# A change to a kernel

A Trainium2 kernel in raw Bass. Each change is traced through the code before it is run; then its result is given, and at the end why.

## The inputs

From the reference program:

~~~python
kernel_name = 'mk_sandwich_d1_jaxref_r4_64e541'
~~~

The reference program's inputs, by name, type and shape:

~~~text
L0_attn_x: float32 [2, 2048, 256]
L0_attn_Wq: float32 [256, 256]
L0_attn_Wk: float32 [256, 256]
L0_attn_Wv: float32 [256, 256]
L0_attn_Wo: float32 [256, 256]
L0_attn_q_norm_w: float32 [16]
L0_attn_k_norm_w: float32 [16]
L0_ffn_w1_w: float32 [1024, 256]
L0_ffn_w1_s: float32 [1024]
L0_ffn_w2_w: float32 [1024, 256]
L0_ffn_w2_s: float32 [1024]
L0_ffn_h1_w: float32 [1024, 1024]
L0_ffn_h1_s: float32 [1024]
L0_ffn_h2_w: float32 [1024, 1024]
L0_ffn_h2_s: float32 [1024]
L0_ffn_w3_w: float32 [256, 1024]
L0_ffn_w3_s: float32 [256]
~~~

## The kernel

This version passes the check below. Parts that the changes do not touch are left out, as marked.

~~~python
from contextlib import ExitStack
import numpy as np
import concourse.bass as bass
from concourse import mybir
F32 = mybir.dt.float32
F32R = mybir.dt.float32r
I32 = mybir.dt.int32
ALU = mybir.AluOpType
ACT = mybir.ActivationFunctionType
AX = mybir.AxisListType
P = 128
B, T, D = 2, 2048, 256
H, HD = 16, 16
HID = 1024
NT = B * T // P
TPB = T // P
DC = D // P
HC = HID // P
QH = 4
NU = B * H // QH
QW = 512
NQT = T // QW
KPQ = QW // P
ROWS = 4 * HD + 1
# ... lines 25 to 29 left out
NG = NT // TG
# ... lines 31 to 36 left out
class Arena:
    def __init__(self, nc, start):
        self.nc, self.at = nc, start
    def __call__(self, name, shape, dt=F32):
        t = self.nc.alloc_sbuf_tensor_at(name, shape, dt, offset=self.at)
        self.at += -(-4 * int(np.prod(shape[1:])) // 32) * 32
        return t
def at(it, per, n):
    return it * per + n
# ... lines 46 to 48 left out
def wait_apart(eng, passed, sem, value):
    eng.wait_ge(sem, value)
    eng.sem_inc(passed, 1)
class Chain:
    def __init__(self, eng, passed, sem, base=0):
        self.eng, self.passed, self.sem, self.base, self.n = eng, passed, sem, base, 0
    def __call__(self, ins):
        self.n += 1
        ins.then_inc(self.sem, 1)
        wait_apart(self.eng, self.passed, self.sem, self.base + self.n)
def ahead(it, j):
    return (it + j // TG, j % TG)
def peeled(eng, n, body):
    body(0, True, False)
    with eng.Fori(1, n - 1) as it:
        body(it, False, False)
    body(n - 1, False, True)
def score_banks():
    out = []
    for qt in reversed(range(NQT)):
        banks, k0 = [], KPQ * qt
        for h in range(QH):
            banks.append(([(k0, h, 0, 512, 0)], [0]))
        for h in range(QH):
            banks.append(([(k0 + 1, h, 128, 384, 0), (k0 + 3, h, 384, 128, 384)], [0, 384]))
        for h in range(0, QH, 2):
            banks.append(([(k0 + 2, h, 256, 256, 0), (k0 + 2, h + 1, 256, 256, 256)], [0, 256]))
        for kb in reversed(range(k0)):
            for h in range(QH):
                banks.append(([(kb, h, 0, 512, 0)], []))
        out.append((qt, banks))
    return out
def score_groups():
    pairs = {3: 2, 2: 3, 1: 1, 0: 2}
    groups = []
    for qt, banks in score_banks():
        n = pairs[qt]
# ... lines 86 to 88 left out
        for i, c in enumerate(cuts):
            groups.append((qt, banks[at_:at_ + c], i == len(cuts) - 1))
            at_ += c
# ... lines 92 to 98 stand in the diff
FIRST = {}
for _i, (_qt, _banks, _) in enumerate(GROUPS):
    for _items, _ in _banks:
        FIRST.setdefault(_items[0][0] // KPQ, _i)
LAST = {qt: i for i, (qt, _, ends) in enumerate(GROUPS) if ends}
def build(nc, x, wq, wk, wv, wo, qw, kw, cos, sin, wffn, w1s, w2s, h1s, h2s, w3s, out):
    def dram(name, shape):
# ... lines 106 to 111 stand in the diff
    with ExitStack() as top:
        g = Shared()
        g.passed = top.enter_context(nc.semaphore("passed"))
        g.kq_in = [top.enter_context(nc.semaphore(f"kq_in{i}")) for i in range(NQT)]
        arena = Arena(nc, -(-nc.sbuf_base // 32) * 32)
        g.ident = arena("ident", [P, P])
# ... lines 118 to 120 left out
        weights_at = arena.at
        work_at = weights_at + W_KEPT * W_CHUNK * 4
        g.Wr = Arena(nc, weights_at)("Wr", [P, W_CHUNKS, W_CHUNK], F32R)
        g.Wf = Arena(nc, weights_at)("Wf", [P, W_CHUNKS, W_CHUNK])
        work = Arena(nc, work_at)
# ... lines 126 to 141 stand in the diff
            return ctx.enter_context(nc.psum_tensor(name, shape, F32))
        def sem(name):
            return ctx.enter_context(nc.semaphore(name))
        X = low("X", [P, NT, D])
        shift = low("shift", [B * H, T])
        W = s_("W", [P, DC, 3 * D])
        C = s_("C", [P, TPB, HD // 2])
        S = s_("S", [P, TPB, HD // 2])
        nw = s_("nw", [P, 2, HD])
        nw_raw = s_("nw_raw", [P, 2, HD])
        T1 = s_("T1", [P, TPB, 2, HD])
        T2 = s_("T2", [P, TPB, 2, HD])
        stats = s_("stats", [P, NT, 6])
        mv = s_("mv", [P, NT, 2])
        std = s_("std", [P, NT])
        rstd = s_("rstd", [P, NT])
# ... lines 158 to 160 left out
        ms = s_("ms", [P, 2, 2 * H])
        rms = s_("rms", [P, 2, 2 * H])
        ri = s_("ri", [P, 2, 2 * H])
# ... lines 164 to 167 left out
        nmr = s_("nmr", [P, NT])
        w_max = s_("w_max", [P, 2])
        w_prod = s_("w_prod", [P, 1])
        hi = low("hi", [P, 2, 4, 2 * P], F32R)
        lo = low("lo", [P, 2, 4, 2 * P], F32R)
# ... lines 173 to 176 left out
        x_in = [sem(f"x_in{i}") for i in range(4)]
        w_in = sem("w_in")
        tab_in = sem("tab_in")
# ... lines 180 to 186 stand in the diff
        norm_ready = sem("norm_ready")
        var_ready = sem("var_ready")
        std_ready = sem("std_ready")
        xn_ready = sem("xn_ready")
        xt_ready = sem("xt_ready")
        xnT_ready = sem("xnT_ready")
# ... lines 193 to 198 stand in the diff
        rb_ready = sem("rb_ready")
        ri_ready = sem("ri_ready")
        rc_ready = sem("rc_ready")
# ... lines 202 to 207 left out
        with nc.Block() as block:
            @block.sync
            def _(sp):
                for s in range(2):
                    sp.nop().then_inc(parts_out[s], 64)
                for i in range(4):
                    n = NT // 4
                    sp.dma_start(X[:, i * n:(i + 1) * n, :], xv[:, i * n:(i + 1) * n, :]).then_inc(x_in[i], 16)
                    if i == 0:
                        for j, w in enumerate((wq, wk, wv)):
                            sp.dma_start(W[:, :, j * D:(j + 1) * D],
                                         w.rearrange("(c p) n -> p c n", p=P)).then_inc(w_in, 16)
                        sp.dma_start(C[:], cos.rearrange("(t p) d -> p t d", p=P)).then_inc(tab_in, 16)
# ... lines 221 to 226 stand in the diff
                    for s in range(2):
                        for part, (buf, ready) in enumerate(((hi, hi_ready), (lo, lo_ready))):
                            sp.wait_ge(ready, at(it, TG, 2 * s + 2))
                            for qk in range(2):
                                dst = qk_parts[part, qk, it // (NG // B)].rearrange("(c p) t -> p c t", p=P)[
                                    :, :, bass.ds((it % (NG // B)) * TG * P + 2 * s * P, 2 * P)]
                                sp.dma_start(dst, buf[:, s, 2 * qk:2 * qk + 2, :].bitcast(F32)).then_inc(
                                    parts_out[s], 16)
                with sp.Fori(0, NG // B) as it:
# ... lines 236 to 247 stand in the diff
            @block.gpsimd
            def _(pool):
                pool.memset(ident[:], 0.0).then_inc(ident_ready, 1)
                pool.wait_ge(ident_ready, 1)
# ... lines 252 to 259 stand in the diff
                        pool.wait_ge(rb_ready, at(it, TG, j + 1))
                        pool.tensor_tensor(rc[:, s, :], ra[:, s, :], rb[:, s, :], ALU.add).then_inc(rc_ready, 1)
                        pool.wait_ge(rc_ready, at(it, TG, j + 1))
                        pool.wait_ge(ri_ready, at(it, TG, j + 1))
                        wait(pool, tq_ready, at(it, TG, j - 1))
                        pool.tensor_tensor(rd[:, s, :].rearrange("p (g d) -> p g d", d=HD),
                                           rc[:, s, :].rearrange("p (g d) -> p g d", d=HD),
                                           ri[:, s, :].unsqueeze(2).to_broadcast([P, 2 * H, HD]),
                                           ALU.mult).then_inc(rd_ready, 1)
                peeled(pool, NG, body)
            @block.scalar
            def _(act):
                act.wait_ge(var_ready, 1)
                nc.scalar.activation(std[:], mv[:, :, 1], ACT.Sqrt).then_inc(std_ready, 1)
                def put_xn(it, j):
                    s, t = j % 2, it * TG + j
                    wait(act, xt_ready, at(it, TG, j - 1))
                    nc.scalar.activation(xn[:, s, :], X[:, t, :], ACT.Identity, bias=nmr[:, bass.ds(t, 1)],
                                         scale=rstd[:, bass.ds(t, 1)]).then_inc(xn_ready, 1)
# ... lines 279 to 288 left out
                def body(it, first, last):
                    for j in range(TG):
                        s = j % 2
                        if not (last and j >= TG - 2):
                            put_xn(*ahead(it, j + 2))
                        if not (last and j == TG - 1):
                            put_xnT(*ahead(it, j + 1))
                        act.wait_ge(qkv_ready, at(it, TG, j + 1))
# ... lines 297 to 303 stand in the diff
                        wait(act, ri_ready, at(it, TG, j - 1))
                        nc.scalar.activation(rms[:, s, :], ms[:, s, :], ACT.Sqrt).then_inc(rms_ready, 1)
                        if not (first and j < 2):
                            put_hi(*ahead(it, j - 2))
                act.wait_ge(norm_ready, 1)
# ... lines 309 to 311 left out
                peeled(act, NG, body)
                put_hi(NG - 1, TG - 2)
# ... lines 314 to 324 stand in the diff
                    for t in range(i * n, (i + 1) * n):
                        nc.vector.bn_stats(stats[:, t, :], X[:, t, :]).then_inc(dve_step, 1)
                for t in range(NT):
                    if t == 0:
                        dve.wait_ge(dve_step, NT)
                    nc.vector.bn_aggr(mv[:, t, :], stats[:, t, :]).then_inc(dve_step, 1)
# ... lines 331 to 336 stand in the diff
                half = HD // 2
                for qk in range(2):
                    for a in range(2):
                        own = nw[:, qk, a * half:(a + 1) * half].unsqueeze(1).to_broadcast([P, TPB, half])
                        other = nw[:, qk, (1 - a) * half:(2 - a) * half].unsqueeze(1).to_broadcast([P, TPB, half])
                        dst = slice(a * half, (a + 1) * half)
                        step(nc.vector.tensor_tensor(T1[:, :, qk, dst], C[:], own, ALU.mult))
# ... lines 344 to 353 stand in the diff
                step(nc.vector.tensor_scalar(w_prod[:], w_prod[:], float(HD), None, ALU.mult))
                dve.wait_ge(zeros_ready, 1)
                nc.vector.tensor_scalar(shift[:], shift[:], w_prod[0:B * H, 0:1], None,
# ... lines 357 to 364 left out
                def body(it, first, last):
                    for j in range(TG):
                        s = j % 2
                        pos = (it % (NG // B)) * TG + j
                        dve.wait_ge(sq_ready, at(it, TG, j + 1))
                        wait(dve, rms_ready, at(it, TG, j - 1))
                        nc.vector.tensor_reduce(ms[:, s, :], sq[:, s, :].rearrange("p (g d) -> p g d", d=HD),
                                                AX.X, ALU.add).then_inc(reduced, 1)
                        dve.wait_ge(reduced, at(it, TG, j + 1))
                        nc.vector.tensor_scalar(ms[:, s, :], ms[:, s, :], 1.0 / HD, RMS_EPS,
                                                ALU.mult, ALU.add).then_inc(ms_ready, 1)
                        wait(dve, rc_ready, at(it, TG, j - 1))
                        dve.wait_ge(sq_ready, at(it, TG, j + 1))
                        qk4 = p_qk[s][:].rearrange("p (k h d) -> p k h d", k=2, d=HD)
                        ra4 = ra[:, s, :].rearrange("p (k h d) -> p k h d", k=2, d=HD)
                        rb4 = rb[:, s, :].rearrange("p (k h d) -> p k h d", k=2, d=HD)
                        nc.vector.tensor_tensor(ra4, qk4, T1[:, pos].unsqueeze(2).to_broadcast([P, 2, H, HD]),
                                                ALU.mult)
                        for a in range(2):
                            ins = nc.vector.tensor_tensor(
                                rb4[:, :, :, a * half:(a + 1) * half], qk4[:, :, :, (1 - a) * half:(2 - a) * half],
                                T2[:, pos, :, a * half:(a + 1) * half].unsqueeze(2).to_broadcast([P, 2, H, half]),
                                ALU.mult)
                        ins.then_inc(rb_ready, 1)
                        dve.wait_ge(rms_ready, at(it, TG, j + 1))
                        wait(dve, rd_ready, at(it, TG, j - 1))
                        nc.vector.reciprocal(ri[:, s, :], rms[:, s, :]).then_inc(ri_ready, 1)
                        if not (first and j < 2):
                            put_lo(*ahead(it, j - 2))
                peeled(dve, NG, body)
# ... lines 395 to 397 left out
            def _(pe):
                pe.wait_ge(ident_ready, 2)
                def turn_x(it, j):
# ... lines 401 to 403 left out
                    for c in range(DC):
                        ins = pe.transpose(p_tp[s][:, c, :], xn[:, s, c * P:(c + 1) * P], ident[:])
                    ins.then_inc(xt_ready, 1)
                def turn_qk(it, j):
# ... lines 408 to 410 left out
                    for c in range(4):
                        ins = pe.transpose(p_tq[s][:, c, :], rd[:, s, c * P:(c + 1) * P], ident[:])
                    ins.then_inc(tq_ready, 1)
                def body(it, first, last):
                    for j in range(TG):
                        s = j % 2
                        if not (last and j == TG - 1):
                            turn_x(*ahead(it, j + 1))
                        pe.wait_ge(xnT_ready, at(it, TG, j + 1))
                        wait(pe, rb_ready, at(it, TG, j - 1))
                        for c in range(DC):
                            pe.matmul(p_qk[s][:], xnT[:, s, c, :], W[:, c, 0:2 * D], start=(c == 0),
                                      stop=(c == DC - 1))
                        wait(pe, v_ready, at(it, TG, j - 1))
                        for c in range(DC):
                            ins = pe.matmul(p_v[s][:], xnT[:, s, c, :], W[:, c, 2 * D:3 * D], start=(c == 0),
                                            stop=(c == DC - 1))
                        ins.then_inc(qkv_ready, 1)
                        if not (first and j < 2):
                            turn_qk(*ahead(it, j - 2))
# ... lines 431 to 443 left out
def load_shift(sp, neg_max, QT, u, piece, landed):
    src = neg_max.rearrange("(u o h) t -> u o h t", h=QH, o=1)[u, :, :, piece * QW:(piece + 1) * QW]
    sp.dma_start(QT[4 * HD:ROWS, :, piece * QW:(piece + 1) * QW].bitcast(F32), src).then_inc(landed, 16)
def rowmax(nc, g, s_, qk_parts, neg_max):
    QT, KT, ident, passed = g.QT, g.KT, g.ident, g.passed
    with ExitStack() as ctx:
        def sem(name):
            return ctx.enter_context(nc.semaphore(name))
# ... lines 452 to 454 left out
        mx = s_("mx", [P, QH * TPB])
        neg = s_("neg", [QH * TPB, P], F32R)
# ... lines 457 to 466 left out
        NR = QH * TPB
        NLOAD = 8 * NQT * 16
        def unbounded(eng):
            return eng.If(eng.value_load(g.qk_small[0:1, 0:1], min_val=0, max_val=1) == 0)
        with nc.Block() as block:
            @block.sync
            def _(sp):
                with unbounded(sp):
                    for piece in range(NQT):
                        load_quad_piece(sp, qk_parts, QT, KT, 0, piece, loaded)
                    with sp.Fori(0, NU) as u:
                        wait_apart(sp, passed, turned, u + 1)
                        for piece in range(NQT):
                            load_quad_piece(sp, qk_parts, QT, KT, (u + 1) % NU, piece, loaded)
                        wait_apart(sp, passed, neg_ready, u + 1)
                        sp.dma_start(neg_max.rearrange("(u h) (t p) -> u (h t) p", h=QH, p=P)[u],
                                     neg[:].bitcast(F32)).then_inc(neg_out, 16)
                    sp.wait_ge(neg_out, NU * 16)
                    sp.wait_ge(loaded, (NU + 1) * NLOAD)
# ... lines 486 to 493 left out
            def _(pe):
                with unbounded(pe):
                    pe.wait_ge(consts_r, 2)
                    with pe.Fori(0, NU) as u:
                        pe.wait_ge(loaded, at(u, NLOAD, NLOAD))
                        for n in range(NR):
                            h, qb = n // TPB, n % TPB
# ... lines 501 to 503 left out
                            q = QT[0:4 * HD, h, qb * P:(qb + 1) * P]
                            for k0 in range(0, keys - P, QW):
                                k1 = min(k0 + QW, keys - P)
                                pe.matmul(buf[:, k0:k1], q, KT[0:4 * HD, h, k0:k1], start=True, stop=True)
                            pe.matmul(buf[:, keys - P:keys], q, KT[0:4 * HD, h, keys - P:keys], start=True, stop=False)
                            pe.matmul(buf[:, keys - P:keys], ident_r[:], future[:], start=False,
                                      stop=True).then_inc(rows_ready, 1)
                        wait_apart(pe, passed, mx_ready, at(u, NR, NR + 2))
                        pe.transpose(p_s[0][0:NR, 0:P], mx[:], ident[:]).then_inc(turned, 1)
                        pe.wait_ge(neg_ready, u + 1)
            @block.vector
            def _(dve):
                with unbounded(dve):
                    dve.wait_ge(consts, 2)
                    nc.vector.tensor_copy(future[:], future_f[:]).then_inc(consts_r, 1)
                    nc.vector.tensor_copy(ident_r[:], ident[:]).then_inc(consts_r, 1)
                    dve.nop().then_inc(mx_ready, 2)
                    with dve.Fori(0, NU) as u:
                        for n in range(NR):
                            keys = (n % TPB + 1) * P
                            dve.wait_ge(rows_ready, at(u, NR, n + 1))
                            nc.vector.tensor_reduce(mx[:, n:n + 1], p_s[n % 2][:, 0:keys], AX.X,
                                                    ALU.max).then_inc(mx_ready, 1)
# ... lines 527 to 533 stand in the diff
            return ctx.enter_context(nc.semaphore(name))
# ... lines 535 to 546 stand in the diff
        probs_ready = sem("probs_ready")
        masked = sem("masked")
        probs_used = sem("probs_used")
        o_copied = sem("o_copied")
        den_ready = sem("den_ready")
        rden_ready = sem("rden_ready")
        o_ready = sem("o_ready")
        o_out = [sem(f"o_out{i}") for i in range(2)]
        NDMA = 9 * 16
        with nc.Block() as block:
            @block.sync
            def _(sp):
                for s in range(2):
                    sp.nop().then_inc(o_out[s], 64)
# ... lines 561 to 567 stand in the diff
                            wait_apart(sp, passed, scores_ready, at(u, NGR, LAST[piece] + 1))
                            load_quad_piece(sp, qk_parts, QT, KT, u + 1, piece, kq_in[piece])
                            load_shift(sp, neg_max, QT, u + 1, piece, kq_in[piece])
                        if i == 1 and not last:
                            wait_apart(sp, passed, w_step, at(u, 3, 3))
                            sp.dma_start(staged[:], wffn[u + 1]).then_inc(w_in, 16)
                        wait_apart(sp, passed, o_ready, at(u, NQT, i + 1))
                        for h in range(QH):
# ... lines 576 to 582 stand in the diff
                    sp.wait_ge(o_out[s], (NU * NQT // 2 + 1) * 64)
            @block.gpsimd
# ... lines 585 to 591 stand in the diff
                def mask(buf, kinds):
                    b0 = 0
                    while b0 < len(kinds):
# ... lines 595 to 602 left out
                        if tri:
                            ins = nc.gpsimd.affine_select(out=v, in_=v, compare_op=ALU.is_ge, fill=0.0, base=0,
                                                          pattern=[[0, v.shape[1]], [1, P]],
# ... lines 606 to 612 stand in the diff
                            n += 1
                            wait_apart(pool, passed, probs_ready, at(u, NGR, i + 1 + 2))
# ... lines 615 to 628 stand in the diff
                with act.Fori(0, NU) as u:
                    for i, (qt, banks, ends) in enumerate(GROUPS):
                        n = len(banks) * QW
                        act.wait_ge(scores_ready, at(u, NGR, i + 1))
                        act.wait_ge(probs_used, at(u, NGR, i + 1))
                        nc.scalar.activation(probs[i % NPB][:, 0:n], p_s[i % 2][:, 0:n],
                                             ACT.Exp).then_inc(probs_ready, 1)
            @block.tensor
            def _(pe):
                pe.nop().then_inc(probs_used, NPB)
                def scores(u, i):
                    qt, banks, _ = GROUPS[i]
                    for piece in range(NQT):
                        if i == FIRST[piece]:
                            pe.wait_ge(kq_in[piece], at(u, NDMA, NDMA))
                    pe.wait_ge(probs_ready, at(u, NGR, i + 1))
                    for n, (items, _) in enumerate(banks):
                        for kb, h, q0, w, c in items:
                            ins = pe.matmul(p_s[i % 2][:, n * QW + c:n * QW + c + w],
                                            KT[:, h, kb * P:(kb + 1) * P],
                                            QT[:, h, qt * QW + q0:qt * QW + q0 + w],
                                            start=True, stop=True)
                    ins.then_inc(scores_ready, 1)
                def values(u, i):
                    qt, banks, ends = GROUPS[i]
                    order = NQT - 1 - qt
                    if i == 0 or GROUPS[i - 1][0] != qt:
                        pe.wait_ge(o_copied, at(u, NQT, order + 1))
                    if qt == NQT - 1:
                        piece = min(kb for items, _ in banks for kb, *_ in items) // KPQ
                        pe.wait_ge(v_in, at(u, NQT, NQT - piece))
                    pe.wait_ge(probs_ready, at(u, NGR, i + 1 + 2))
                    if HAS_TRI[i]:
                        pe.wait_ge(masked, at(u, NMASK, sum(HAS_TRI[:i + 1])))
                    for n, (items, _) in enumerate(banks):
                        for kb, h, q0, w, c in items:
                            ins = pe.matmul(p_o[order % 2][h * STRIP:(h + 1) * STRIP, q0:q0 + w],
                                            V[:, kb, h, :], probs[i % NPB][:, n * QW + c:n * QW + c + w],
                                            start=(kb == KPQ * qt), stop=(kb == (0 if qt else 3)),
                                            skip_group_check=True)
                    ins.then_inc(probs_used, 1)
                def body(u, first, last):
                    for i in range(NGR):
                        if i + 2 < NGR:
# ... lines 673 to 686 stand in the diff
                def round_weights(u):
                    dve.wait_ge(w_in, at(u, 16, 16))
                    nc.vector.tensor_copy(g.Wr[:, u, :], staged[:]).then_inc(w_step, 1)
# ... lines 690 to 693 left out
                    nc.vector.tensor_reduce(g.w_diff[:, bass.ds(u, 1)], staged[:], AX.X, ALU.max,
                                            apply_absolute_value=True).then_inc(w_step, 1)
                with dve.Fori(0, NU) as u:
                    for i, qt in enumerate(reversed(range(NQT))):
                        dve.wait_ge(probs_used, at(u, NGR, LAST[qt] + 1 + NPB))
                        nc.vector.tensor_copy(o_sb[i % 2][:], p_o[i % 2][:]).then_inc(o_copied, 1)
# ... lines 700 to 709 stand in the diff
    ident, passed = g.ident, g.passed
    N_LATE = W_CHUNKS - W_KEPT
    with ExitStack() as ctx:
        def sem(name):
            return ctx.enter_context(nc.semaphore(name))
        Wo = s_("Wo", [P, DC, D])
        X = s_("X_again", [P, NT, D])
# ... lines 717 to 721 left out
        mv = s_("mv2", [P, 2, TG, 2])
# ... lines 723 to 743 left out
        std_ready = sem("std_m")
# ... lines 745 to 749 left out
        NCH = X2_STEP + TG + TG + 1
        with nc.Block() as block:
            @block.sync
            def _(sp):
                sp.nop().then_inc(stored, 32)
                sp.dma_start(Wo[:], wo.rearrange("(c p) n -> p c n", p=P)).then_inc(wo_in, 16)
                def load(turn):
                    sp.dma_start(at_in[:], attn_t[turn // (NG // B)].rearrange("(c p) t -> p c t", p=P)[
                        :, :, bass.ds((turn % (NG // B)) * QW, QW)]).then_inc(attn_in, 16)
                load(0)
                sp.dma_start(X[:], x.rearrange("(t p) d -> p t d", p=P)).then_inc(x_in, 16)
                for i in range(N_LATE):
                    sp.dma_start(staged[:, i, :], wffn[W_KEPT + i]).then_inc(w_in, 16)
                with sp.Fori(0, NG) as it:
                    wait_apart(sp, passed, y_ready, at(it, TG, TG))
                    load((it + 1) % NG)
                    wait_apart(sp, passed, step_m, at(it, NCH, X2_STEP))
                    sp.dma_start(x2_s.rearrange("(g t) p d -> g p t d", t=TG)[it], x2[:]).then_inc(stored, 16)
                    wait_apart(sp, passed, xfT_ready, at(it, TG, TG))
                    sp.dma_start(xf_t.rearrange("(c p) t -> p c t", p=P)[:, :, bass.ds(it * QW, QW)],
# ... lines 770 to 773 left out
            def _(pe):
                pe.wait_ge(wo_in, 16)
                with pe.Fori(0, NG) as it:
# ... lines 777 to 783 left out
                    for j in range(TG):
                        for c in range(DC):
                            ins = pe.transpose(p_x[j][:, c, :], xf[:, j, c * P:(c + 1) * P], ident[:])
# ... lines 787 to 798 left out
            def _(act):
# ... lines 800 to 802 left out
                with act.Fori(0, NG) as it:
                    for k in range(2):
                        act.wait_ge(var_ready, at(it, 2, k + 1))
                        nc.scalar.activation(sd[:, k], mv[:, k, :, 1], ACT.Sqrt).then_inc(std_ready, 1)
# ... lines 807 to 811 left out
            def _(dve):
                dve.wait_ge(x_in, 16)
                with dve.Fori(0, NG) as it:
                    step = Chain(dve, passed, step_m, at(it, NCH, 0))
# ... lines 816 to 822 left out
                    dve.wait_ge(std_ready, at(it, 2, 1))
# ... lines 824 to 837 left out
                    dve.wait_ge(std_ready, at(it, 2, 2))
# ... lines 839 to 852 left out
def ffn(nc, g, s_, wffn, w1s, w2s, h1s, h2s, w3s, x2_s, xf_t, out):
    passed = g.passed
    with ExitStack() as ctx:
        def sem(name):
            return ctx.enter_context(nc.semaphore(name))
# ... lines 858 to 864 left out
        mv = s_("mv3", [P, TG, 2])
# ... lines 866 to 896 left out
        std_ready = sem("std_f")
        ob_ready = sem("ob_ready")
        out_done = sem("out_done")
        NCH = TG + TG + 1 + TG
# ... lines 901 to 916 left out
        with nc.Block() as block:
            @block.sync
            def _(sp):
# ... lines 920 to 930 left out
                with sp.If(sp.value_load(g.w_exact[0:1, 0:1], min_val=0, max_val=1) == 0):
                    for i in range(W_CHUNKS):
                        sp.dma_start(g.Wf[:, i, :], wffn[i]).then_inc(w_in[max(0, (i + 1) // 4)], 16)
# ... lines 934 to 937 left out
                def body(it, first):
                    wait_apart(sp, passed, pe_ready, at(it, USES, 2 * HC))
                    load_xf((it + 1) % NG)
                    if not first:
                        wait_apart(sp, passed, ob_ready, it)
                        store(it - 1)
                        load_x2(it)
# ... lines 945 to 1016 left out
            def _(act):
                act.nop().then_inc(h23_ready, 2 * HC)
                act.wait_ge(s_in, 5 * 16)
                def tail(turn):
                    act.wait_ge(var_ready, turn + 1)
                    nc.scalar.activation(sd[:], mv[:, :, 1], ACT.Sqrt).then_inc(std_ready, 1)
                def program(exact):
                    def body(it, first):
                        for m in range(HC):
                            n = 2 * m
                            act.wait_ge(pe_ready, at(it, USES, n + 1))
                            act.wait_ge(h1_ready, at(it, HC, m + 1))
                            nc.scalar.activation(gate[m % 2][:], bank[n % NBK][:], ACT.Silu,
                                                 scale=S[:, 0, m:m + 1]).then_inc(gate_ready, 1)
                        if not first:
                            tail(it - 1)
                        for layer, whole_out in ((2, hb), (3, ha)):
                            for m in range(HC):
                                n = layer * HC + m
                                k = (layer - 1) * HC + m
                                act.wait_ge(pe_ready, at(it, USES, n + 1))
                                if exact:
                                    act.wait_ge(parts_ready, at(it, NPARTS, 2 * k + 2))
                                dst = temp[k % NT_][:] if exact else whole_out[:, m, :]
                                nc.scalar.activation(dst, bank[n % NBK][:], ACT.Gelu,
                                                     scale=S[:, layer, m:m + 1]).then_inc(h23_ready, 1)
# ... lines 1043 to 1048 left out
            def _(dve):
# ... lines 1050 to 1066 left out
                def tail(turn):
                    step = Chain(dve, passed, step_f, at(turn, NCH, 0))
# ... lines 1069 to 1073 left out
                    nc.vector.tensor_scalar(mv[:, :, 1], mv[:, :, 1], LN_EPS, None, ALU.add).then_inc(var_ready, 1)
                    dve.wait_ge(std_ready, turn + 1)
# ... lines 1076 to 1085 left out
                def program(exact):
                    if exact:
                        split_input(0)
                    def body(it, first):
                        for m in range(HC):
                            n = 2 * m + 1
                            dve.wait_ge(pe_ready, at(it, USES, n + 1))
                            dve.wait_ge(gate_ready, at(it, HC, m + 1))
                            if exact:
                                dve.wait_ge(parts_ready, at(it, NPARTS, 2 * m + 2))
                            dst = temp[m % NT_][:] if exact else ha[:, m, :]
                            nc.vector.scalar_tensor_tensor(out=dst, in0=bank[n % NBK][:], scalar=S[:, 1, m:m + 1],
                                                           in1=gate[m % 2][:], op0=ALU.mult,
                                                           op1=ALU.mult).then_inc(h1_ready, 1)
                            if exact:
                                dve.wait_ge(h1_ready, at(it, HC, 2 + m + 1))
                                split(it, m, ha_s, m)
                        if not first:
                            tail(it - 1)
                        if exact:
                            for layer, dst in ((2, hb_s), (3, ha_s)):
                                for m in range(HC):
                                    dve.wait_ge(h23_ready, at(it, 2 * HC, 2 * HC + (layer - 2) * HC + m + 1))
                                    split(it, (layer - 1) * HC + m, dst, m)
                                if layer == 2:
                                    split_input(it + 1)
                        for j in range(TG):
                            n = 4 * HC + j
                            dve.wait_ge(pe_ready, at(it, USES, n + 1))
                            nc.vector.tensor_tensor(y[:, j], bank[n % NBK][:, 0:D], S3[:], ALU.mult).then_inc(y_ready, 1)
# ... lines 1116 to 1150 left out
~~~

## The check

Each version is built for the chip and then run in the instruction-level simulator with its race detector on. The run must end, and the outputs must be finite and agree with the reference within bounds. A version can fail by a data race, a semaphore race, a deadlock, NaN or inf, wrong values, a read of memory that it has not written, or a refusal by the build. The simulator fills memory that was never written with NaN and refuses most reads of bytes that still belong to an earlier tile. The race detector takes semaphore waits and drains, with what follows from them, as order. Queue order serves between TensorE's matmuls and transposes, except in the row-tile case below; on another engine it does not order a compute instruction's write after an earlier compute instruction's read, whatever the distance. It also counts as data races, when nothing orders them, two engines on one PSUM bank and 32-partition quadrant, reads included; two matmuls from different row tiles of one tiling mode into one bank and quadrant; and two Pool instructions in which different Q7 cores both read or both write the same 16 partitions, the cores being counted from each operand's start partition. A wait on an engine's compute instruction covers its earlier compute instructions. Most reads of SBUF or PSUM bytes last written under another tensor's name are refused, padding included.

## Change 1, to the kernel above

~~~diff
--- before.py
+++ after.py
@@ -92,7 +92,8 @@
     return groups
 GROUPS = score_groups()
 NGR = len(GROUPS)
-NPB = 3
+NPB = 6
+LAG = 2
 assert NGR % NPB == 0
 HAS_TRI = [any(tri for _, tri in banks) for _, banks, _ in GROUPS]
 NMASK = sum(HAS_TRI)
@@ -106,6 +107,7 @@
         return nc.dram_tensor(name, shape, F32, kind="Internal").ap()
     qk_parts = dram("qk_parts", [2, 2, B, H * HD, T])
     neg_max = dram("neg_max", [B * H, T])
+    v_second = dram("v_second", [H // QH, P, TPB * QH * HD])
     attn_t = dram("attn_t", [B, H * HD, T])
     x2_s = dram("x2_s", [NT, P, D])
     xf_t = dram("xf_t", [D, B * T])
@@ -126,16 +128,18 @@
         g.QT = work("QT", [P, QH, T], F32R)
         g.KT = work("KT", [P, QH, T], F32R)
         g.V = work("V", [P, TPB, QH, STRIP])
-        g.vres = work("vres", [P, NU, TPB, QH * HD])
-        rest_at = work.at
-        prep(nc, g, Arena(nc, weights_at), Arena(nc, rest_at), x, wq, wk, wv, qw, kw, cos, sin, qk_parts, neg_max)
+        vres_at, rest_at = work.at, work.at + NU * TPB * QH * HD * 4
+        g.vall = Arena(nc, vres_at)("vall", [P, NU, TPB, QH * HD])
+        g.vres = work("vres", [P, H // QH, TPB, QH * HD])
+        prep(nc, g, Arena(nc, weights_at), Arena(nc, rest_at), x, wq, wk, wv, qw, kw, cos, sin, qk_parts, neg_max,
+             v_second)
         rowmax(nc, g, Arena(nc, weights_at), qk_parts, neg_max)
-        attention(nc, g, Arena(nc, rest_at), wffn, qk_parts, neg_max, attn_t)
+        attention(nc, g, work, wffn, qk_parts, neg_max, v_second, attn_t)
         after = Arena(nc, weights_at + W_CHUNKS * W_CHUNK * 4)
         mix(nc, g, after, x, wo, wffn, attn_t, x2_s, xf_t)
         ffn(nc, g, Arena(nc, weights_at + W_CHUNKS * W_CHUNK * 4), wffn, w1s, w2s, h1s, h2s, w3s, x2_s, xf_t, out)
-def prep(nc, g, low, high, x, wq, wk, wv, qw, kw, cos, sin, qk_parts, neg_max):
-    ident, vres, passed = g.ident, g.vres, g.passed
+def prep(nc, g, low, high, x, wq, wk, wv, qw, kw, cos, sin, qk_parts, neg_max, v_second):
+    ident, vall, passed = g.ident, g.vall, g.passed
     with ExitStack() as ctx:
         s_ = high
         def ps(name, shape):
@@ -180,7 +184,7 @@
         ident_ready = sem("ident_ready")
         zeros_ready = sem("zeros_ready")
         pads_ready = sem("pads_ready")
-        dve_pad = sem("dve_pad")
+        ones_in = sem("ones_in")
         shift_ready = sem("shift_ready")
         shift_out = sem("shift_out")
         dve_step = sem("dve_step")
@@ -193,6 +197,7 @@
         qkv_ready = sem("qkv_ready")
         sq_ready = sem("sq_ready")
         v_ready = sem("v_ready")
+        v_out = sem("v_out")
         reduced = sem("reduced")
         ms_ready = sem("ms_ready")
         rms_ready = sem("rms_ready")
@@ -221,6 +226,9 @@
                         sp.dma_start(S[:], sin.rearrange("(t p) d -> p t d", p=P)).then_inc(tab_in, 16)
                         sp.dma_start(nw_raw[:, 0, :], qw.partition_broadcast(P)).then_inc(tab_in, 16)
                         sp.dma_start(nw_raw[:, 1, :], kw.partition_broadcast(P)).then_inc(tab_in, 16)
+                sp.wait_ge(pads_ready, 3)
+                sp.dma_start(g.KT[4 * HD:ROWS, :, :].bitcast(F32),
+                             g.V[0:QH].rearrange("h k n e -> h (k n e)")).then_inc(ones_in, 16)
                 sp.wait_ge(shift_ready, 1)
                 sp.dma_start(neg_max, shift[:]).then_inc(shift_out, 16)
                 def parts(it):
@@ -236,12 +244,15 @@
                     parts(it)
                 for s in range(2):
                     sp.wait_ge(parts_out[s], (NG // B + 1) * 64)
-                sp.wait_ge(pads_ready, 1)
-                sp.wait_ge(dve_pad, 3)
+                sp.wait_ge(ones_in, 16)
                 for piece in reversed(range(NQT)):
                     load_quad_piece(sp, qk_parts, g.QT, g.KT, 0, piece, g.kq_in[piece])
                 with sp.Fori(NG // B, NG) as it:
                     parts(it)
+                sp.wait_ge(v_ready, NT)
+                sp.dma_start(v_second.rearrange("u p e -> p u e"),
+                             vall[:, H // QH:NU].rearrange("p u k e -> p u (k e)")).then_inc(v_out, 16)
+                sp.wait_ge(v_out, 16)
                 for s in range(2):
                     sp.wait_ge(parts_out[s], (NG + 1) * 64)
                 sp.wait_ge(shift_out, 16)
@@ -252,8 +263,9 @@
                 pool.affine_select(out=ident[:], in_=ident[:], compare_op=ALU.not_equal, fill=1.0, base=0,
                                    pattern=[[-1, P]], channel_multiplier=1).then_inc(ident_ready, 1)
                 pool.memset(shift[:], 0.0).then_inc(zeros_ready, 1)
-                pool.wait_ge(zeros_ready, 1)
                 pool.memset(g.V[:], 1.0).then_inc(pads_ready, 1)
+                pool.memset(g.KT[:].bitcast(F32), 0.0).then_inc(pads_ready, 1)
+                pool.memset(g.QT[:].bitcast(F32), 0.0).then_inc(pads_ready, 1)
                 def body(it, first, last):
                     for j in range(TG):
                         s = j % 2
@@ -297,7 +309,7 @@
                         wait(act, ms_ready, at(it, TG, j - 1))
                         nc.scalar.activation(sq[:, s, :], p_qk[s][:], ACT.Square).then_inc(sq_ready, 1)
                         nc.scalar.copy(
-                            vres[:, bass.ds((it // (NG // B)) * (H // QH), H // QH),
+                            vall[:, bass.ds((it // (NG // B)) * (H // QH), H // QH),
                                  (it % (NG // B)) * TG + j, :],
                             p_v[s][:].rearrange("p (u e) -> p u e", e=QH * HD)).then_inc(v_ready, 1)
                         act.wait_ge(ms_ready, at(it, TG, j + 1))
@@ -314,11 +326,6 @@
                 put_hi(NG - 1, TG - 1)
             @block.vector
             def _(dve):
-                pad = slice(4 * HD, P)
-                nc.vector.memset(g.QT[pad, :, :].bitcast(F32), 0.0).then_inc(dve_pad, 1)
-                nc.vector.memset(g.KT[pad, :, :].bitcast(F32), 0.0).then_inc(dve_pad, 1)
-                dve.wait_ge(dve_pad, 2)
-                nc.vector.memset(g.KT[4 * HD:ROWS, :, :].bitcast(F32), 1.0).then_inc(dve_pad, 1)
                 for i in range(4):
                     n = NT // 4
                     dve.wait_ge(x_in[i], 16)
@@ -331,6 +338,10 @@
                 dve.wait_ge(dve_step, 2 * NT)
                 nc.vector.tensor_scalar(mv[:, :, 1], mv[:, :, 1], LN_EPS, None, ALU.add).then_inc(var_ready, 1)
                 step = Chain(dve, passed, dve_step, 2 * NT)
+                dve.wait_ge(std_ready, 1)
+                step(nc.vector.reciprocal(rstd[:], std[:]))
+                nc.vector.scalar_tensor_tensor(out=nmr[:], in0=mv[:, :, 0], scalar=-1.0, in1=rstd[:],
+                                               op0=ALU.mult, op1=ALU.mult).then_inc(norm_ready, 1)
                 dve.wait_ge(tab_in, 64)
                 step(nc.vector.tensor_scalar(nw[:, 0, :], nw_raw[:, 0, :], HD ** -0.5, None, ALU.mult))
                 step(nc.vector.tensor_copy(nw[:, 1, :], nw_raw[:, 1, :]))
@@ -344,10 +355,6 @@
                         step(nc.vector.scalar_tensor_tensor(out=T2[:, :, qk, dst], in0=S[:],
                                                             scalar=1.0 if a else -1.0, in1=other,
                                                             op0=ALU.mult, op1=ALU.mult))
-                dve.wait_ge(std_ready, 1)
-                step(nc.vector.reciprocal(rstd[:], std[:]))
-                nc.vector.scalar_tensor_tensor(out=nmr[:], in0=mv[:, :, 0], scalar=-1.0, in1=rstd[:],
-                                               op0=ALU.mult, op1=ALU.mult).then_inc(norm_ready, 1)
                 step(nc.vector.tensor_reduce(w_max[:], nw[:], AX.X, ALU.max, apply_absolute_value=True))
                 step(nc.vector.tensor_tensor(w_prod[:], w_max[:, 0:1], w_max[:, 1:2], ALU.mult))
                 step(nc.vector.tensor_scalar(g.qk_small[:], w_prod[:], MAX_SCORE / HD, None, ALU.is_le))
@@ -527,7 +534,7 @@
                         dve.wait_ge(turned, u + 1)
                         nc.vector.tensor_scalar(neg[:], p_s[0][0:NR, 0:P], -1.0, None, ALU.mult).then_inc(neg_ready, 1)
                         dve.wait_ge(neg_out, at(u, 16, 16))
-def attention(nc, g, s_, wffn, qk_parts, neg_max, attn_t):
+def attention(nc, g, s_, wffn, qk_parts, neg_max, v_second, attn_t):
     QT, KT, V, vres, kq_in, passed = g.QT, g.KT, g.V, g.vres, g.kq_in, g.passed
     with ExitStack() as ctx:
         def sem(name):
@@ -535,12 +542,12 @@
         probs = [s_(f"probs{i}", [P, 3 * QW]) for i in range(NPB)]
         o_sb = [s_(f"o_sb{i}", [P, QW]) for i in range(2)]
         den = s_("den", [P, QW])
-        rden = s_("rden", [P, QW])
         staged = s_("staged", [P, W_CHUNK])
         o_norm = [s_(f"o_norm{i}", [P, QW]) for i in range(2)]
         p_s = [ctx.enter_context(nc.psum_tensor(f"p_sc{i}", [P, 3 * QW], F32)) for i in range(2)]
         p_o = [ctx.enter_context(nc.psum_tensor(f"p_o{i}", [P, QW], F32)) for i in range(2)]
         w_in = sem("w_staged")
+        v_loaded = sem("v_loaded")
         w_step = sem("w_step")
         v_in = sem("v_in")
         scores_ready = sem("scores_ready")
@@ -561,7 +568,7 @@
                 for piece in reversed(range(NQT)):
                     load_shift(sp, neg_max, QT, 0, piece, kq_in[piece])
                 sp.dma_start(staged[:], wffn[0]).then_inc(w_in, 16)
-                def body(u, last):
+                def body(u, last, load_v=False):
                     b, quad = u // (H // QH), u % (H // QH)
                     for i, piece in enumerate(reversed(range(NQT))):
                         if not last:
@@ -576,7 +583,12 @@
                             sp.dma_start(attn_t[b].rearrange("(q h d) t -> q h d t", h=QH, d=HD)[
                                 quad, h, :, piece * QW:(piece + 1) * QW],
                                 o_norm[i % 2][h * STRIP:h * STRIP + HD, :]).then_inc(o_out[i % 2], 16)
-                with sp.Fori(0, NU - 1) as u:
+                    if load_v:
+                        wait_apart(sp, passed, v_in, at(u, NQT, NQT))
+                        sp.dma_start(vres[:, u].rearrange("p k e -> p (k e)"), v_second[u]).then_inc(v_loaded, 16)
+                with sp.Fori(0, H // QH) as u:
+                    body(u, False, load_v=True)
+                with sp.Fori(H // QH, NU - 1) as u:
                     body(u, False)
                 body(NU - 1, True)
                 for s in range(2):
@@ -585,7 +597,7 @@
             def _(pool):
                 def put_v(u, piece):
                     nc.gpsimd.tensor_copy(V[:, piece * KPQ:(piece + 1) * KPQ, :, 0:HD],
-                                          vres[:, u, piece * KPQ:(piece + 1) * KPQ, :].rearrange(
+                                          vres[:, u % (H // QH), piece * KPQ:(piece + 1) * KPQ, :].rearrange(
                                               "p k (h d) -> p k h d", d=HD)).then_inc(v_in, 1)
                 for piece in reversed(range(NQT)):
                     put_v(0, piece)
@@ -606,7 +618,7 @@
                                                           channel_multiplier=-1)
                         b0 = m
                     return ins
-                def body(u, last):
+                def body(u, last, second):
                     n = 0
                     for i, (qt, banks, ends) in enumerate(GROUPS):
                         if HAS_TRI[i]:
@@ -615,14 +627,18 @@
                             mask(probs[i % NPB], [tuple(tri) for _, tri in banks]).then_inc(masked, 1)
                             if not HAS_TRI[(i + 1) % NGR] or GROUPS[(i + 1) % NGR][0] != qt:
                                 if not last and qt < NQT - 1:
-                                    pool.wait_ge(probs_used, at(u, NGR, LAST[qt + 1] + 1 + NPB))
+                                    wait_apart(pool, passed, probs_used, at(u, NGR, LAST[qt + 1] + 1 + NPB))
+                                    if second:
+                                        pool.wait_ge(v_loaded, at(u, 16, 32 - (H // QH) * 16))
                                     put_v(u + 1, qt + 1)
                     if not last:
                         pool.wait_ge(probs_used, at(u, NGR, LAST[0] + 1 + NPB))
                         put_v(u + 1, 0)
-                with pool.Fori(0, NU - 1) as u:
-                    body(u, False)
-                body(NU - 1, True)
+                with pool.Fori(0, H // QH - 1) as u:
+                    body(u, False, False)
+                with pool.Fori(H // QH - 1, NU - 1) as u:
+                    body(u, False, True)
+                body(NU - 1, True, False)
             @block.scalar
             def _(act):
                 act.nop().then_inc(probs_ready, 2)
@@ -673,14 +689,15 @@
                             scores(u, i + 2)
                         elif not last:
                             scores(u + 1, i + 2 - NGR)
-                        if i >= 1:
-                            values(u, i - 1)
+                        if i >= LAG:
+                            values(u, i - LAG)
                         elif not first:
-                            values(u - 1, NGR - 1)
+                            values(u - 1, NGR + i - LAG)
                 scores(0, 0)
                 scores(0, 1)
                 peeled(pe, NU, body)
-                values(NU - 1, NGR - 1)
+                for i in range(LAG):
+                    values(NU - 1, NGR - LAG + i)
             @block.vector
             def _(dve):
                 dve.nop().then_inc(o_copied, 2)
@@ -700,10 +717,10 @@
                         wait_apart(dve, passed, o_copied, at(u, NQT, i + 1 + 2))
                         nc.vector.stream_shuffle(den[:], o_sb[i % 2][:], [HD] * STRIP).then_inc(den_ready, 1)
                         dve.wait_ge(den_ready, at(u, NQT, i + 1))
-                        nc.vector.reciprocal(rden[:], den[:]).then_inc(rden_ready, 1)
+                        nc.vector.reciprocal(den[:], den[:]).then_inc(rden_ready, 1)
                         dve.wait_ge(rden_ready, at(u, NQT, i + 1))
                         dve.wait_ge(o_out[i % 2], at(u, 128, 64 * (i // 2) + 64))
-                        nc.vector.tensor_tensor(o_norm[i % 2][:], o_sb[i % 2][:], rden[:], ALU.mult).then_inc(o_ready, 1)
+                        nc.vector.tensor_tensor(o_norm[i % 2][:], o_sb[i % 2][:], den[:], ALU.mult).then_inc(o_ready, 1)
                         if i == 0:
                             round_weights(u)
 def mix(nc, g, s_, x, wo, wffn, attn_t, x2_s, xf_t):
~~~

### Trace

1. Inventory, in the diff's order.
 - `NPB` goes from 3 to 6, and `LAG = 2` is new.
 - DRAM tensor `v_second` [4, 128, 4096-byte rows] is new.
 - `vall` and `vres` are allocated at one offset, and `attention` takes the `work` arena.
 - `prep` gains `ones_in` and `v_out` and drops `dve_pad`. SP copies ones from `g.V` to row 64 of `g.KT` and stores `vall` units 4 to 7.
 - Pool memsets V, KT and QT, and a `zeros_ready` wait goes. ACT writes `vall`. The DVE memsets go, and the `rstd`/`nmr` pair moves up.
 - `attention`: `rden` goes and `den` is reused. `v_loaded` is new, SP reloads `vres[:, u]`, and `put_v` reads `vres[:, u % 4]`. Pool's loop is split, and PE values lag by 2.

2. Constants. B = 2, H = 16 and QH = 4 give NU = 8 and H // QH = 4. The banks per query tile are 58, 42, 26 and 10. Part of the cutting code is left out. Groups of up to three banks, with `pairs` groups of two, give 20, 15, 9 and 4, so NGR = 48, and 48 % 6 = 0. `assert NGR % NPB == 0` would then hold.

3. Space. `vall` takes 8·16·64·4 = 32768 bytes and `vres` takes 16384. The attention arena starts 16384 bytes lower, gains 3·6144 = 18432 and loses 2048 for `rden`. Its end moves by 18432 − 2048 − 16384 = 0 bytes. Nothing grows.

4. Do the Pool memsets reach the loads in order? `pads_ready` takes three increments and SP waits for 3 before the ones copy. It then waits `ones_in` 16 before `load_quad_piece`. The source is 4 partitions × 16·4·32 = 2048 ones, and the destination is one partition × 4 × 2048, so the counts agree. The destination has a leading size-1 dim that the source lacks. Nothing printed says whether the builder objects. Pool does not touch KT afterwards, and row 64 keeps its ones because the loads fill rows 0 to 63. The removed Pool wait stood between writes of different tensors.

5. The moved DVE pair. `step = Chain(..., 2 * NT)` starts before it. The reciprocal is step 1 and waits `dve_step` 2NT + 1, and `nmr` then reads `rstd`. ACT's Sqrt needs only `var_ready`, which was raised before. No cycle appears, and later steps count on by `self.n`.

6. Store of `vall`. SP waits `v_ready` NT = 32, so every ACT copy is complete. It stores units 4 to 7 and waits `v_out` 16. Probs may then overwrite that upper half in the next block.

7. Lag. Group i in ACT waits `probs_used` i + 1 with 6 preloaded, so values 0 to i − 6 are done and slot i % 6 is free. PE issues scores(i + 2) after values up to i − 3. Scores(i + 2) needs exp i, which needs values i − 6, already issued. For i = 0 of a later unit, `values(u - 1, 46)` runs, and for i = 1 it is 47. The tail issues 46 and 47. No cycle is seen.

8. `den` in place. The reciprocal waits `den_ready`, then the multiply reads `den`. The next shuffle writes `den` after `wait_apart(dve, passed, o_copied, ...)`. That wait is on a DVE copy later than the multiply, so it covers the multiply's read.

9. Who writes the bytes that `vres` reads first? The new lines are `g.vall = Arena(nc, vres_at)("vall", ...)` and `g.vres = work("vres", [P, H // QH, ...])`, both at `vres_at`. Arena passes the name to `alloc_sbuf_tensor_at`, so they are two tensors with separate names. In `prep`, ACT writes `vall[:, bass.ds(...)]`. With it = 0, j = 0 that is units 0 to 3, tile 0, the lower 16384 bytes. No printed line in `prep` or `rowmax` writes under the name `vres`.

10. In `attention`, `vres` is `g.vres`. Pool's opening loop `for piece in reversed(range(NQT)): put_v(0, piece)` begins with `put_v(0, 3)`, which reads `vres[:, 0, 12:16, :]`. The only SP write under that name is `sp.dma_start(vres[:, u]..., v_second[u])`. It follows `wait_apart(sp, passed, v_in, at(u, NQT, NQT))`, which is 4 at u = 0, so it needs all four `put_v(0, ...)` first. The first read therefore always meets bytes last written as `vall`. The check refuses most reads of bytes last written under another tensor's name. The numbers would have been right, but the ownership is not. Units 1, 2 and 3 are read the same way by `put_v(u + 1, ...)`, before any reload of their slots.

11. The reload semaphore. SP issues reload 0 after `v_in` 4 and reload 1 after `v_in` 8. Pool first waits `v_loaded` at u = 3, for 48 + 32 − 64 = 16. No printed wait on `v_loaded` comes before reload 1 is issued. The Trainium skill's DMA page says that two DMAs in flight on one semaphore can let a wait pass before the first has landed. The 16 could be met by a mix of increments if nothing else orders them, a possible semaphore race. It sits at Pool's u = 3, well after the read of step 10.

12. Write after read on the reload: `v_in` 4(u + 1) covers every `put_v` of unit u, so slot u is free when SP refills it. Units 4 to 7 map to slots 0 to 3, as `u % 4` reads them.

13. Ranking. The read of `vres` under bytes written as `vall` is certain on every schedule and comes with the first Pool instruction of the attention block that reads it. The shared `v_loaded` is a second, later doubt, and the size-1 dim of the ones copy is a small open risk at the build. The forecast is a refused read of memory holding another tensor's data.

Verdict before the run: it reads memory that it has not written, or goes out of bounds (chance of passing: 4 in 100).

### Result

The version read memory that it had not written, or went out of bounds.

~~~text
RuntimeError: Attempt to read data for sbuf tensor vres_59 (id: 16) accessed memory that's potentially conflicting with
  - vall_58 (line 41, 
~~~

## Trying a fix

Steps 9 and 10 found this: `vres_59` reads bytes that ACT wrote as `vall_58`. The message is cut after "line 41". Attention must use the writing name, with 16384 bytes still reserved. Step 11's doubt is met too: reloads sharing `v_loaded` need an order between their increments.

~~~diff
--- before.py
+++ after.py
@@ -131,5 +131,5 @@
         vres_at, rest_at = work.at, work.at + NU * TPB * QH * HD * 4
         g.vall = Arena(nc, vres_at)("vall", [P, NU, TPB, QH * HD])
-        g.vres = work("vres", [P, H // QH, TPB, QH * HD])
+        work.at += (H // QH) * TPB * QH * HD * 4
         prep(nc, g, Arena(nc, weights_at), Arena(nc, rest_at), x, wq, wk, wv, qw, kw, cos, sin, qk_parts, neg_max,
              v_second)
@@ -536,5 +536,5 @@
                         dve.wait_ge(neg_out, at(u, 16, 16))
 def attention(nc, g, s_, wffn, qk_parts, neg_max, v_second, attn_t):
-    QT, KT, V, vres, kq_in, passed = g.QT, g.KT, g.V, g.vres, g.kq_in, g.passed
+    QT, KT, V, vres, kq_in, passed = g.QT, g.KT, g.V, g.vall, g.kq_in, g.passed
     with ExitStack() as ctx:
         def sem(name):
@@ -587,4 +587,5 @@
                         wait_apart(sp, passed, v_in, at(u, NQT, NQT))
                         sp.dma_start(vres[:, u].rearrange("p k e -> p (k e)"), v_second[u]).then_inc(v_loaded, 16)
+                        wait_apart(sp, passed, v_loaded, at(u, 16, 16))
                 with sp.Fori(0, H // QH) as u:
                     body(u, False, load_v=True)
~~~

Units 0 to 3 are now written, read and reloaded under `vall`, and the arena still starts 16384 bytes above `vres_at`, so no space total moves. Each reload lands before SP issues the next, so `v_loaded` counts 16 to 64 are unambiguous. SP waits only for its own DMA, which closes no cycle. The main risk is that `probs` overlaps the unused upper half of `vall`; ownership by bytes allows it. Left-out lines may hide another fault. Chance of passing: 80 in 100.

The patched version passed the check.

The pass confirms the name repair: the refused read is gone, and space and counts hold; the patched version was not run on a chip. The patch cures the fault and keeps the change. The renaming leaves every address of the program as it was and only meets the check's rule of names; the added wait alone changes the order. "Reloads sharing `v_loaded` need an order between their increments" was shown by no run, and no run tested the added wait alone. It adds more order than the refused read called for: SP gives up the overlap of each reload with its next loads.

## Why change 1 failed

The deciding rule is the check's: most reads of bytes last written under another tensor's name are refused, whatever their value. Before the change one tensor `vres` of `NU` units was written by ACT in `prep` and read by `put_v`, and the attention arena began behind it, so the rule was met. By the code's layout only the checker objects to this read: units 0 to 3 start at the same offset per partition in both tensors, and no printed line overwrites that half in between, so a chip would read the right values (not run).

The trace in hindsight. The forecast was right, and steps 9 and 10 decided it. Step 9 slips in "tile 0, the lower 16384 bytes": for it = 0, j = 0 the ACT copy writes 4·64·4 = 1024 bytes per partition, while units 0 to 3 together span 16384. The 48 groups, the space change of 0 and the `v_loaded` wait of 16 at u = 3 hold; step 2 leans on left-out cutting lines. The patched version keeps the ones copy, which settles step 4's doubt about the build. By the code, the shared `v_loaded` of steps 11 and 13 need not be a semaphore race: before reload 1 SP waits `o_ready` for u = 1, i = 2, which DVE raises behind its wait on `o_out[0]` for stores that SP issued after reload 0. No run reported one. The patched version waits for each reload, so its pass does not show whether that wait was needed.

To carry over. When a buffer is split into two tensors allocated at one offset, find for each read the last write to its bytes before it, which for most reads must be under the same tensor's name; identical offsets and layout do not satisfy this checker.
